# A change to a kernel

A Trainium2 kernel in raw Bass. Each change is traced through the code before it is run; then its result is given, and at the end why.

## The inputs

From the reference program:

~~~python
kernel_name = 'mk_decoder_preln_d1_seqx_r2_47ac77'
~~~

The reference program's inputs, by name, type and shape:

~~~text
x: float32 [16, 224, 512]
ctx_1024: float32 [16, 750, 512]
mask_1x1xSxS2_fk1: float32 [1, 1, 224, 750]
L0_attn_norm_w: float32 [512]
L0_attn_W_in: float32 [512, 2048]
L0_attn_conv_w: float32 [1024, 4]
L0_attn_conv_b: float32 [1024]
L0_attn_W_x: float32 [1024, 96]
L0_attn_W_dt: float32 [64, 1024]
L0_attn_b_dt: float32 [1024]
L0_attn_A_log: float32 [1024, 16]
L0_attn_D: float32 [1024]
L0_attn_W_out: float32 [1024, 512]
L0_xattn_Wq: float32 [512, 512]
L0_xattn_bq: float32 [512]
L0_xattn_Wk: float32 [512, 512]
L0_xattn_bk: float32 [512]
L0_xattn_Wv: float32 [512, 512]
L0_xattn_bv: float32 [512]
L0_xattn_Wo: float32 [512, 512]
L0_xattn_bo: float32 [512]
L0_ffn_w1: float32 [2048, 512]
L0_ffn_b1: float32 [2048]
L0_ffn_w2: float32 [512, 2048]
L0_ffn_b2: float32 [512]
~~~

## The kernel

This version passes the check below. Parts that the changes do not touch are left out, as marked.

~~~python
from contextlib import ExitStack
import numpy as np
import concourse.bass as bass
from concourse import mybir
P = 128
F32 = mybir.dt.float32
F32R = mybir.dt.float32r
ALU = mybir.AluOpType
ACT = mybir.ActivationFunctionType
AX_X = mybir.AxisListType.X
BANK = 512
EPS = 1e-5
NEG_INF_SCALE = -1e9
LOG1P_SMALL = 2.0 ** -8
class Memory:
    def __init__(self, nc, stack, prefix):
        self.nc, self.stack, self.prefix = nc, stack, prefix
    def sbuf(self, name, shape, dtype=F32):
        return self.stack.enter_context(self.nc.sbuf_tensor(self.prefix + name, shape, dtype))
# ... lines 20 to 22 left out
    def inside(self, name, shape, start, dtype=F32):
        return self.nc.alloc_sbuf_tensor_at(self.prefix + name, shape, dtype, offset=start)
# ... lines 25 to 33 left out
class Steps:
    def __init__(self, engine, sem):
        self.engine, self.sem, self.count = engine, sem, 0
    def after(self, instruction):
        instruction.then_inc(self.sem, 1)
        self.count += 1
    def settle(self):
        self.engine.wait_ge(self.sem, self.count)
class Shared:
    def __init__(self, mem, D, F):
        start = mem.arena("shared", [P, D // P, F])
        row = 4 * F
        def parts(name, first):
            return [mem.inside(f"{name}_{n}", [P, D // P, D], start + (first + r) * row, F32R)
                    for n, r in (("hi", 1), ("lo", 0))]
        self.w_in = [mem.inside(f"w_in{i}", [P, D // P, 2 * P], start + i * row // 2) for i in range(3)]
# ... lines 50 to 55 stand in the diff
    engine = steps.engine
    steps.after(engine.tensor_tensor(tmp, guess, guess, ALU.mult))
    steps.settle()
    steps.after(engine.tensor_tensor(tmp, tmp, value, ALU.mult))
    steps.settle()
    steps.after(engine.tensor_scalar(tmp, tmp, -0.5, 1.5, ALU.mult, ALU.add))
    steps.settle()
    return engine.tensor_tensor(out, tmp, guess, ALU.mult)
def mamba_phase(nc, t, x1_dram, bc_dram, du_dram, v_dram, mv1, wsum, shared):
    B, L, D = t["x"].shape
    TT = L // 2
    KD = D // P
    DI = t["W_out"].shape[0]
    M = DI // P
# ... lines 70 to 74 left out
    TAPS = t["conv_w"].shape[1]
    DA = 2
    RING = 8
    REPS = 3
    PAIRS = M // 2
    SLOTS = G4 * M
# ... lines 81 to 87 left out
    WINS = len(shared.w_in)
    KC = 125
    CHUNKS = t["ctxT"].shape[2] // KC
# ... lines 91 to 93 left out
    with ExitStack() as stack:
        mem = Memory(nc, stack, "a_")
# ... lines 96 to 104 left out
        ident = mem.sbuf("ident", [P, P])
# ... lines 106 to 119 left out
        hT = mem.sbuf("hT", [P, KD, L])
# ... lines 121 to 135 left out
        S = mem.semaphores(
            "weights", "w_out_in", "w_in0", "w_in1", "w_in2", "wk_in", "wv_in", "ctx0", "ctx1",
            "v_ps", "v", "v_out0", "v_out1",
            "xin0", "xin1", "xin2", "xin3", "xout0", "xout1", "xout2", "xout3", "piece", "bc_stored",
            "bc0", "bc1", "du_out", "rep0", "rep1", "rep2",
            "a_exp", "const", "log_small", "squares", "guess", "gain", "h", "res", "hT_ps", "hT", "x_ps", "z_ps",
# ... lines 142 to 158 left out
        def rows(buffer):
# ... lines 160 to 162 left out
        def tensor_program():
            freed = [None] * BANKS
            turn = [0]
            def take_bank(unit, sem, value):
# ... lines 167 to 192 left out
            def project(b, name, pair):
                pe.wait_ge(S["hT"], 2 * (b + 1))
                unit = in_unit(b, name, pair)
                pe.wait_ge(S[f"w_in{unit % WINS}"], 16 * (unit // WINS + 1))
# ... lines 197 to 259 left out
        def scalar_program():
            steps = Steps(act, S["act_step"])
            def decays(g):
# ... lines 263 to 269 left out
                for q in range(Q):
                    e = act.activation(rows(states[:, g % DA, :])[:, q, 1:ROW], rep[tile % REPS][:, j, 0, :], ACT.Exp,
                                       scale=a_neg[:, g % SLOTS, q:q + 1])
                e.then_inc(S["dA"], 1)
            def guess_rsqrt(b):
# ... lines 275 to 277 left out
                act.activation(guess[:], guess[:], ACT.Exp, scale=-0.5).then_inc(S["guess"], 1)
            def normalise(b):
# ... lines 280 to 282 left out
                for i in range(2):
                    act.activation(h[:, i, :], xt[b % XS][:, i, :], ACT.Identity, scale=rsqrt[:, 1, i:i + 1],
                                   bias=gain[:, 0, i:i + 1]).then_inc(S["h"], 1)
                act.wait_ge(S["h"], 2 * (b + 1))
                for i in range(2):
                    e = act.activation(xt[b % XS][:, i, :], xt[b % XS][:, i, :], ACT.Identity, scale=gain[:, 1, i:i + 1],
                                       bias=gain[:, 2, i:i + 1])
                e.then_inc(S["res"], 1)
            def keep_hT(b):
                if b:
                    act.wait_ge(S["z_ps"], PAIRS * b)
                for half in range(2):
                    act.wait_ge(S["hT_ps"], 2 * b + half + 1)
# ... lines 296 to 299 left out
                    e.then_inc(S["hT"], 1)
            def keep_v(b, c):
# ... lines 302 to 305 left out
                act.activation(v_out[n % 2][0:KC, :], work[0:KC, bank_of["v", b, c], :], ACT.Copy).then_inc(S["v"], 1)
            def last_tap(b, pair):
                bank = bank_of["x", b, pair]
                act.wait_ge(S["x_ps"], PAIRS * b + pair + 1)
                if b:
                    act.wait_ge(S["dt"], b)
                for j in range(2):
                    m = 2 * pair + j
                    tap = act.activation(conv[:, m, :], work[:, bank, j * L:(j + 1) * L], ACT.Identity,
                                         scale=conv_w[:, m, TAPS - 1:TAPS], bias=conv_b[:, m:m + 1])
                tap.then_inc(S["tap"], 1)
            def keep_z(b, pair):
                bank = bank_of["z", b, pair]
                act.wait_ge(S["z_ps"], PAIRS * b + pair + 1)
# ... lines 320 to 344 left out
            def softplus_parts(b, pair):
                n = PAIRS * b + pair
                cols = slice(2 * pair, 2 * pair + 2)
# ... lines 348 to 355 left out
                act.activation(view, conv[:, cols, :], ACT.Square, scale=3.0 ** -0.5,
                               bias=series_bias[:]).then_inc(S["square"], 1)
            def softplus_log(b, pair):
                n = PAIRS * b + pair
                cols = slice(2 * pair, 2 * pair + 2)
# ... lines 361 to 419 left out
        def vector_program():
# ... lines 421 to 445 left out
            def softplus_series(b, pair):
                cols = slice(2 * pair, 2 * pair + 2)
# ... lines 448 to 470 left out
            def add_y(turn_of):
# ... lines 472 to 475 left out
                dve.tensor_tensor(dst, dst, yps[:, 0:2 * L].rearrange("p (j l) -> p j l", j=2),
                                  ALU.add).then_inc(S["y"], 1)
            def add_residual(b, i):
                bank = bank_of["o", b, i]
                dve.wait_ge(S["o_ps"], 2 * b + i + 1)
                dve.wait_ge(S["res"], b + 1)
                dve.tensor_tensor(xt[b % XS][:, i, :], xt[b % XS][:, i, :], work[0:TT, bank, :],
                                  ALU.add).then_inc(S["sum"], 1)
# ... lines 484 to 487 left out
            def split_hi():
                dve.wait_ge(S["wk_in"], 16)
                dve.tensor_copy(shared.k[0][:], shared.raw_k[:]).then_inc(S["kv_hi"], 1)
# ... lines 491 to 522 left out
        def gpsimd_program():
            steps = Steps(pool, S["pool_step"])
            def squares_of(b):
# ... lines 526 to 530 left out
                pool.tensor_scalar(squares[:, 1, :], mv[:, :, 1], 1.0 + EPS, EPS * EPS, ALU.mult,
                                   ALU.add).then_inc(S["squares"], 1)
            def gains(b):
                pool.wait_ge(S["guess"], b + 1)
                pool.wait_ge(S["squares"], b + 1)
                if b:
                    pool.wait_ge(S["res"], b)
# ... lines 538 to 542 left out
            def inputs(g):
# ... lines 544 to 548 left out
                if g >= RING:
                    pool.wait_ge(S["y_ps"], (g - RING) // G4 + 1)
# ... lines 551 to 557 left out
            def softplus_sum(b):
                pool.wait_ge(S["part"], PAIRS * (b + 1))
                pool.wait_ge(S["log_part"], PAIRS * (b + 1))
                pool.tensor_tensor(dt, dt, conv[:], ALU.add).then_inc(S["dt"], 1)
# ... lines 562 to 566 left out
            def gate(b):
                pool.wait_ge(S["y"], PAIRS * (b + 1))
# ... lines 569 to 596 left out
        def sync_program():
# ... lines 598 to 636 left out
            def load_wk():
                for n in range(CHUNKS * B - 2, CHUNKS * B):
                    sp.wait_ge(S[f"v_out{n % 2}"], 16 * (n // 2 + 1))
                sp.dma_start(shared.raw_k[:], t["Wk"].rearrange("(k p) d -> p k d", p=P)).then_inc(S["wk_in"], 16)
            def load_w_in(b, name, pair):
                unit = in_unit(b, name, pair)
                if unit >= WINS:
                    before = unit - WINS
                    sp.wait_ge(S["z_ps" if before % 2 else "x_ps"], before // 2 + 1)
                first = 2 * pair * P + (DI if name == "z" else 0)
                sp.dma_start(w_in[unit % WINS][:],
                             t["W_in"].rearrange("(k p) m -> p k m", p=P)[:, :, first:first + 2 * P]
                             ).then_inc(S[f"w_in{unit % WINS}"], 16)
            def load_ctx(n):
                if n >= 2:
                    sp.wait_ge(S["v_ps"], 2 * (n - 1))
                b, first = n // (CHUNKS // 2), n % (CHUNKS // 2) * 2 * KC
# ... lines 654 to 656 left out
            def store_v(b, c):
                n = CHUNKS * b + c
                sp.wait_ge(S["v"], n + 1)
                sp.dma_start(v_dram[b, c * KC:(c + 1) * KC, :], v_out[n % 2][0:KC, :]).then_inc(S[f"v_out{n % 2}"], 16)
# ... lines 661 to 703 left out
def rstd_of_rows(act, steps, mem, S, mv, rstd):
    dve = steps.engine
    rows, tiles, _ = mv.shape
    var_eps, guess, tmp = (mem.sbuf(n, [rows, tiles]) for n in ("row_var", "row_guess", "row_tmp"))
    dve.tensor_scalar(var_eps[:], mv[:, :, 1], EPS, None, ALU.add).then_inc(S["row_var"], 1)
# ... lines 709 to 711 left out
    act.activation(guess[:], guess[:], ACT.Exp, scale=-0.5).then_inc(S["row_guess"], 1)
    dve.wait_ge(S["row_guess"], 1)
    newton_rsqrt(steps, rstd[:], guess[:], var_eps[:], tmp[:]).then_inc(S["rstd"], 1)
def attention_phase(nc, t, x1_dram, x2_dram, v_dram, mv_dram, mv1, mv2, shared):
    B, D, KEYS = t["ctxT"].shape
    L = x1_dram.shape[1]
    TT = L // 2
    KD = D // P
    HEADS = 16
    DH = D // HEADS
    GROUP = P // DH
    GROUPS = HEADS // GROUP
    SLOTS = HEADS
    KC = 125
    CHUNKS = KEYS // KC
    HALF = KEYS // 2
# ... lines 728 to 734 stand in the diff
    assert KC * CHUNKS == KEYS and CHUNKS % 2 == 0 and 2 * L <= BANK and HPAD <= BANK
    pe, act, dve, pool, sp = nc.tensor, nc.scalar, nc.vector, nc.gpsimd, nc.sync
    with ExitStack() as stack:
        mem = Memory(nc, stack, "b_")
        wk = shared.k
        wq = mem.sbuf("wq", [P, KD, D])
        wo = mem.sbuf("wo", [P, KD, D])
        bq = mem.sbuf("bq", [P, KD])
        bk = mem.sbuf("bk", [P, KD])
        bv = mem.sbuf("bv", [P, KD])
        bv_wide = mem.sbuf("bv_wide", [P, KD, TT])
        bo = mem.sbuf("bo", [P, D])
# ... lines 747 to 769 stand in the diff
        tps = mem.psum("tps", [P, 2, BANK])
        ups = mem.psum("ups", [P, 2, BANK])
# ... lines 772 to 790 stand in the diff
            def take_bank(unit, sem, value):
                bank = bank_of[unit] = count[0] % 2
                count[0] += 1
                if freed[bank] is not None:
                    pe.wait_ge(*freed[bank])
                freed[bank] = (S[sem], value)
                return bank
            def signal(unit, instruction):
                unit_of[unit] = unit_of.get("last", 0) + 1
                unit_of["last"] = unit_of[unit]
                instruction.then_inc(S["unit"], 1)
            def transpose_h(b, part):
                bank = take_bank(("hT", b, part), "hT", 2 * b + part + 1)
                pe.wait_ge(S["ln"], b + 1)
                for k2 in range(2):
                    for i in range(2):
                        mm = pe.transpose(ups[:, bank, k2 * L + i * TT:k2 * L + (i + 1) * TT],
                                          ln[:, i, (2 * part + k2) * P:(2 * part + k2 + 1) * P], ident[0:TT, 0:TT])
                signal(("hT", b, part), mm)
            def project_k(b, g, half):
                G = b * GROUPS + g
                bank = take_bank(("k", G, half), "k32", 2 * G + half + 1)
                pe.wait_ge(S["ctx_lo"], KD * (b + 1))
                cols = slice(half * HPAD, (half + 1) * HPAD)
                for n, (i, j) in enumerate(TERMS):
                    for k in range(KD):
                        mm = pe.matmul(ups[:, bank, 0:HPAD], wk[i][:, k, g * P:(g + 1) * P], ctx[j][:, k, cols],
                                       start=(n == 0 and k == 0), stop=(n == 2 and k == KD - 1))
                signal(("k", G, half), mm)
            def value_bias():
                bank = take_bank("bv", "bo", 1)
                pe.wait_ge(S["bv"], 1)
# ... lines 823 to 826 left out
                signal("bv", mm)
            def project_q(b, g):
                G = b * GROUPS + g
                bank = take_bank(("q", G, 0), "q32", G + 1)
                pe.wait_ge(S["hT"], 2 * (b + 1))
                if G == 0:
                    pe.wait_ge(S["wq_in"], 16)
                for k in range(KD):
                    mm = pe.matmul(ups[:, bank, 0:L], wq[:, k, g * P:(g + 1) * P], hT[:, k, :],
# ... lines 836 to 867 stand in the diff
                pe.wait_ge(S["rwide"], G + 1)
                for i in range(2):
                    mm = pe.matmul(ups[:, bank, i * TT:(i + 1) * TT], rwide[:, i].rearrange("p j d -> p (j d)"),
                                   ident[0:TT, 0:TT], start=True, stop=True)
                signal(("r", G, 0), mm)
            def weigh_v(b, g):
                G = b * GROUPS + g
                bank = take_bank(("pv", G, 0), "oT", G + 1)
                pe.wait_ge(S["pt_act"], 2 * GROUP * (G + 1))
                pe.wait_ge(S["pt_dve"], GROUP * (G + 1))
                pe.wait_ge(S[f"v{b % 2}"], 16 * (b // 2 + 1))
                for c in range(CHUNKS):
# ... lines 880 to 886 stand in the diff
                pe.wait_ge(S["oT"], GROUPS * (b + 1))
                for g in range(GROUPS):
                    mm = pe.matmul(ups[0:TT, bank, :], oT[b % 2][:, g, i * TT:(i + 1) * TT], wo[:, g, :],
                                   start=(g == 0), stop=(g == GROUPS - 1))
                signal(("o", b, i), mm)
# ... lines 892 to 902 stand in the diff
                        project_k(b, (at + 6) // 4, 0)
                    if -5 <= at < -5 + SLOTS and (at + 5) % 4 == 0:
# ... lines 905 to 927 stand in the diff
                if b:
                    act.wait_ge(S["unit"], unit_of["q", b * GROUPS - 1, 0])
                act.activation(hT[:, 2 * part:2 * part + 2, :],
                               ups[:, bank_of["hT", b, part], 0:2 * L].rearrange("p (k l) -> p k l", k=2),
                               ACT.Copy).then_inc(S["hT"], 1)
            def keep_k(G, half):
# ... lines 934 to 942 stand in the diff
                g = G % GROUPS
                act.wait_ge(S["unit"], unit_of["q", G, 0])
# ... lines 945 to 976 stand in the diff
                    act.wait_ge(S["oT"], G)
                act.activation(rb[:], ups[:, bank_of["r", G, 0], 0:L], ACT.Copy).then_inc(S["rb"], 1)
            def sign_w1(k):
# ... lines 980 to 995 stand in the diff
                        keep_k(b * GROUPS + (at + 6) // 4, 0)
                    if -5 <= at < -5 + SLOTS and (at + 5) % 4 == 0:
# ... lines 998 to 1014 stand in the diff
                if b:
                    dve.wait_ge(S["unit"], unit_of["hT", b - 1, 1])
                else:
                    dve.wait_ge(S["rstd"], 1)
                for i in range(2):
                    e = dve.tensor_scalar(ln[:, i, :], xt[b % 2][:, i, :], mv1[:, 2 * b + i, 0:1],
                                          rstd[:, 2 * b + i:2 * b + i + 1], ALU.subtract, ALU.mult)
                e.then_inc(S["ln"], 1)
            def split_ctx(b, k):
                n = b * KD + k
                dve.wait_ge(S[f"raw{n % RAWS}"], 16 * (n // RAWS + 1))
                if b:
                    dve.wait_ge(S["unit"], unit_of["k", b * GROUPS - 1, 1])
                dve.tensor_copy(ctx[0][:, k, :], raw[n % RAWS][:]).then_inc(S["ctx_hi"], 1)
            def widen_bv():
                dve.tensor_copy(bv_wide[:], bv[:].unsqueeze(2).broadcast_to([P, KD, TT])).then_inc(S["bv"], 1)
            def fold_bv():
# ... lines 1032 to 1074 stand in the diff
                if G:
                    dve.wait_ge(S["unit"], unit_of["r", G - 1, 0])
                steps.after(dve.reciprocal(rsum[:], esum[:, :, g * GROUP:(g + 1) * GROUP]))
                steps.settle()
                for i in range(2):
                    e = dve.tensor_copy(rwide[:, i], rsum[:, i, :].unsqueeze(2).broadcast_to([TT, GROUP, DH]))
                e.then_inc(S["rwide"], 1)
            def scale_o(b, g):
                G = b * GROUPS + g
                dve.wait_ge(S["pv"], G + 1)
                dve.wait_ge(S["rb"], G + 1)
                if b >= 2:
                    dve.wait_ge(S["unit"], unit_of["o", b - 2, 1])
                dve.tensor_tensor(oT[b % 2][:, g, :], ups[:, bank_of["pv", G, 0], 0:L], rb[:],
                                  ALU.mult).then_inc(S["oT"], 1)
            def add_residual(b, i):
                dve.wait_ge(S["unit"], unit_of["o", b, i])
                dve.wait_ge(S["res"], b + 1)
                dve.tensor_tensor(xt[b % 2][:, i, :], xt[b % 2][:, i, :], ups[0:TT, bank_of["o", b, i], :],
                                  ALU.add).then_inc(S["x2"], 1)
            def row_stats(b):
                dve.wait_ge(S["x2"], 2 * (b + 1))
                if b:
                    dve.wait_ge(S["stats"], b)
                for i in range(2):
                    e = dve.bn_stats(stats[:, i, :], xt[b % 2][:, i, :])
                e.then_inc(S["x2_read"], 1)
                dve.wait_ge(S["x2_read"], b + 1)
                for i in range(2):
                    e = dve.bn_aggr(mv2[:, 2 * b + i, :], stats[:, i, :])
                e.then_inc(S["stats"], 1)
# ... lines 1106 to 1125 stand in the diff
                    at = slot - b * SLOTS
                    if at in (-8, -7):
                        split_ctx(b, 2 * (at + 8))
# ... lines 1129 to 1142 stand in the diff
                        add_residual(b, 0)
                    if at == SLOTS + 7:
                        add_residual(b, 1)
        def gpsimd_program():
            last = []
            def in_order():
                if last:
                    pool.wait_ge(*last.pop())
            def split_ctx(b, k):
                n = b * KD + k
                pool.wait_ge(S["ctx_hi"], n + 1)
                if b:
                    pool.wait_ge(S["unit"], unit_of["k", b * GROUPS - 1, 1])
                in_order()
                pool.tensor_tensor(ctx[1][:, k, :], raw[n % RAWS][:], ctx[0][:, k, :].bitcast(F32),
                                   ALU.subtract).then_inc(S["ctx_lo"], 1)
                last.append((S["ctx_lo"], n + 1))
            def add_bo(b):
                pool.wait_ge(S["ln"], b + 1)
                in_order()
                if b == 0:
                    pool.wait_ge(S["bo"], 1)
                for i in range(2):
                    e = pool.tensor_tensor(xt[b % 2][:, i, :], xt[b % 2][:, i, :], bo[0:TT, :], ALU.add)
                e.then_inc(S["res"], 1)
                last.append((S["res"], b + 1))
            for slot in slots:
                for b in range(B):
                    at = slot - b * SLOTS
                    if at in (-8, -7):
                        split_ctx(b, 2 * (at + 8))
                        split_ctx(b, 2 * (at + 8) + 1)
                    if at == -6:
                        add_bo(b)
        def sync_program():
            def load_x1(b):
                if b >= 2:
                    sp.wait_ge(S[f"xout{b % 2}"], 16 * (b // 2))
                    sp.wait_ge(S["x2_read"], b - 1)
                sp.dma_start(xt[b % 2][:], x1_dram[b].rearrange("(i p) d -> p i d", p=TT)).then_inc(S[f"xin{b % 2}"], 16)
            def load_ctx(b, k):
                n = b * KD + k
                if n >= RAWS:
                    sp.wait_ge(S["ctx_lo"], n - RAWS + 1)
                sp.dma_start(raw[n % RAWS][:, 0:KEYS],
                             t["ctxT"][b].rearrange("(k p) s -> p k s", p=P)[:, k, :]).then_inc(S[f"raw{n % RAWS}"], 16)
# ... lines 1189 to 1195 left out
            def load_v(b):
                if b >= 2:
                    sp.wait_ge(S["pv"], GROUPS * (b - 1))
                sp.dma_start(v[b % 2][:], v_dram[b].rearrange("(c p) d -> p c d", p=KC)).then_inc(S[f"v{b % 2}"], 16)
            def load_w1():
                sp.wait_ge(S["unit"], unit_of["k", B * GROUPS - 1, 1])
                sp.dma_start(shared.raw_1[:], t["w1T"].rearrange("(k p) f -> p k f", p=P)).then_inc(S["w1_in"], 16)
            sp.wait_ge(S["pads"], RAWS)
            for slot in slots:
                if slot == N_ALL - 6:
# ... lines 1206 to 1221 left out
        for tile in raw:
            dve.memset(tile[:, KEYS:KPAD], 0.0).then_inc(S["pads"], 1)
# ... lines 1224 to 1227 left out
        act.dma_start(bo[:], t["bo"].partition_broadcast(P)).then_inc(S["rows"], 16)
# ... lines 1229 to 1237 left out
def ffn_phase(nc, t, x2_dram, mv_dram, out, wsum, shared):
    B, L, D = x2_dram.shape
    TILES = 4
    T = TILES * P
    STEPS = B * L // T
    KD = D // P
    F = t["w1"].shape[0]
    FT = F // P
# ... lines 1246 to 1248 left out
    with ExitStack() as stack:
        mem = Memory(nc, stack, "c_")
        s1 = shared.s1
        place = mem.arena("w2", [P, FT, D])
# ... lines 1253 to 1255 left out
        ident = mem.sbuf("ident", [P, P])
# ... lines 1257 to 1264 left out
        ln = mem.sbuf("ln", [P, TILES, D])
        hT = [[mem.sbuf(f"hT{i}_{n}", [P, KD, T], F32R) for n in ("hi", "lo")] for i in range(2)]
# ... lines 1267 to 1269 left out
        tps = mem.psum("tps", [P, BANK])
        fps = mem.psum("fps", [P, 3, BANK])
        ops = mem.psum("ops", [P, TILES, BANK])
        S = mem.semaphores(
            "weights", *(f"w2_{a}" for a in range(KD)), "xin0", "xin1", "xin2", "xout0", "xout1", "xout2",
            "mv_in", "row_var", "row_log", "row_guess", "rstd", "alpha1", "const", "alpha2_ps", "alpha2", "sign",
            "ln", "res", "h_ps", "h_hi", "h_lo", "f_ps", "gelu", "g_hi", "g_lo", "o_ps", "o_tile", "prod", "sum",
            "dve_step")
# ... lines 1278 to 1283 left out
        def tensor_program():
# ... lines 1285 to 1290 left out
            def transpose_h(c, k):
                pe.wait_ge(S["ln"], c + 1)
# ... lines 1293 to 1338 left out
        def scalar_program():
# ... lines 1340 to 1344 left out
            def keep_h(c, k):
# ... lines 1346 to 1348 left out
                act.activation(hT[c % 2][0][:, k, :], tps[:, 0:T], ACT.Copy).then_inc(S["h_hi"], 1)
            def gelu(n):
# ... lines 1351 to 1354 left out
                act.activation(g32[n % 2][:], fps[:, n % 3, 0:T], ACT.Gelu, scale=alpha1[:, f:f + 1],
                               bias=b1[:, f:f + 1]).then_inc(S["gelu"], 1)
# ... lines 1357 to 1365 left out
        def vector_program(steps):
            dve.wait_ge(S["weights"], 16 * 3)
            dve.tensor_scalar(alpha1[:], wsum[:, 0:FT], 1.0 / D, None, ALU.mult).then_inc(S["alpha1"], 1)
            dve.tensor_reduce(alpha2[:], wsum[:, FT:].rearrange("p (r c) -> p r c", c=F // D), AX_X,
                              ALU.add).then_inc(S["const"], 1)
# ... lines 1371 to 1376 left out
            dve.tensor_copy(alpha2_row[:], tps[:, 0:D]).then_inc(S["alpha2"], 1)
            dve.wait_ge(S["alpha2"], 1)
            dve.wait_ge(S["rstd"], 1)
            def normalise(c):
# ... lines 1381 to 1387 left out
                e.then_inc(S["ln"], 1)
            def split_h(c, k):
                hi, lo = hT[c % 2]
                dve.wait_ge(S["h_hi"], c * KD + k + 1)
                dve.tensor_tensor(lo[:, k, :], tps[:, 0:T], hi[:, k, :].bitcast(F32), ALU.subtract).then_inc(S["h_lo"], 1)
# ... lines 1393 to 1416 left out
        def gpsimd_program():
            pool.wait_ge(S["weights"], 16 * 3)
            def add_b2(c):
                pool.wait_ge(S["ln"], c + 1)
                for i in range(TILES):
                    e = pool.tensor_tensor(xt[c % 3][:, i, :], xt[c % 3][:, i, :], b2[:], ALU.add)
                e.then_inc(S["res"], 1)
            def split_g(n):
                hi, lo = gT[n % (LAG + 1)]
                pool.wait_ge(S["g_hi"], n + 1)
                pool.tensor_tensor(lo[:], g32[n % 2][:], hi[:].bitcast(F32), ALU.subtract).then_inc(S["g_lo"], 1)
            def add_out(c):
                pool.wait_ge(S["res"], c + 1)
                for i in range(TILES):
                    m = c * TILES + i
                    pool.wait_ge(S["prod"], m + 1)
                    pool.tensor_tensor(xt[c % 3][:, i, :], xt[c % 3][:, i, :], prod[m % 2][:],
                                       ALU.add).then_inc(S["sum"], 1)
# ... lines 1435 to 1473 left out
def decoder_layer(nc, t, out):
    B, L, D = t["x"].shape
    TT = L // 2
    N = (t["W_x"].shape[1] - t["W_dt"].shape[0]) // 2
    F = t["w1"].shape[0]
# ... lines 1479 to 1484 left out
    with ExitStack() as stack:
        mem = Memory(nc, stack, "")
# ... lines 1487 to 1489 left out
        shared = Shared(mem, D, F)
# ... lines 1491 to 1493 left out
def kernel(**inputs):
# ... lines 1495 to 1508 left out
    arrays = {"x": i["x"], "ctxT": i["ctx_1024"].transpose(0, 2, 1), "mask": i["mask_1x1xSxS2_fk1"][0, 0],
              "ident": np.eye(P, dtype=np.float32), "fold": np.tile(np.eye(32, dtype=np.float32), (4, 1)), **mamba, **xattn, **ffn}
# ... lines 1511 to 1518 left out
~~~

## The check

Each version is built for the chip and then run in the instruction-level simulator with its race detector on. The run must end, and the outputs must be finite and agree with the reference within bounds. A version can fail by a data race, a semaphore race, a deadlock, NaN or inf, wrong values, a read of memory that it has not written, or a refusal by the build. The simulator fills memory that was never written with NaN and refuses most reads of bytes that still belong to an earlier tile.

## Change 1, to the kernel above

~~~diff
--- before.py
+++ after.py
@@ -50,6 +50,7 @@
         self.v_out = [mem.inside(f"v_out{i}", [P, D], start + (6 + i) * row // 4) for i in range(2)]
         self.wv = mem.inside("wv", [P, D // P, D], start + 2 * row)
         self.ctx = [mem.inside(f"ctx{i}", [P, D // P, D // 2], start + (6 + i) * row // 2) for i in range(2)]
+        self.spare = start + 2 * row
         self.raw_k, self.k = mem.inside("raw_k", [P, D // P, D], start), parts("wk", 0)
         self.raw_1, self.s1 = mem.inside("raw_w1", [P, D // P, F], start), mem.inside("s1", [P, D // P, F], start, F32R)
 def newton_rsqrt(steps, out, guess, value, tmp):
@@ -728,7 +729,6 @@
     HPAD = HALF + HALF % 2
     KPAD = 2 * HPAD
     PAIRS = CHUNKS // 2
-    RING = GROUP + 1
     RAWS = 4
     SCALE = float(DH) ** -0.5
     N_ALL = B * SLOTS
@@ -747,23 +747,22 @@
         ident = mem.sbuf("ident", [P, P])
         mask = mem.sbuf("mask", [TT, 2, KEYS])
         rstd = mem.sbuf("rstd", [TT, 2 * B])
-        raw = [mem.sbuf(f"raw{i}", [P, KPAD]) for i in range(RAWS)]
+        raw = [mem.inside(f"raw{i}", [P, KPAD], shared.spare + 4 * i * KPAD) for i in range(RAWS)]
         ctx = [mem.sbuf(f"ctx_{n}", [P, KD, KPAD], F32R) for n in ("hi", "lo")]
         k32 = [mem.sbuf(f"k32_{i}", [P, KPAD]) for i in range(2)]
         q32 = [mem.sbuf(f"q32_{i}", [P, L]) for i in range(2)]
-        k_stack = [mem.sbuf(f"k_stack{j}", [P, KPAD], F32R) for j in range(GROUP)]
-        q_stack = [mem.sbuf(f"q_stack{j}", [P, L], F32R) for j in range(GROUP)]
         v = [mem.sbuf(f"v{i}", [KC, CHUNKS, D]) for i in range(2)]
         xt = [mem.sbuf(f"xt{i}", [TT, 2, D]) for i in range(2)]
         ln = mem.sbuf("ln", [TT, 2, D])
         stats = mem.sbuf("stats", [TT, 2, 6])
         hT = mem.sbuf("hT", [P, KD, L])
-        sc = [mem.sbuf(f"sc{i}", [TT, 2, KEYS]) for i in range(2)]
-        nmax = mem.sbuf("nmax", [TT, 2, HEADS])
+        sc = [mem.sbuf(f"sc{i}", [TT, GROUP, KEYS]) for i in range(2)]
+        half_min = mem.sbuf("half_min", [TT, 2, GROUP])
+        nmax = mem.sbuf("nmax", [TT, 2, GROUP])
         esum = mem.sbuf("esum", [TT, 2, HEADS])
         rsum = mem.sbuf("rsum", [TT, 2, GROUP])
         rwide = mem.sbuf("rwide", [TT, 2, GROUP, DH])
-        pT = [mem.sbuf(f"pT{i}", [KC, CHUNKS, L]) for i in range(RING)]
+        pT = [mem.sbuf(f"pT{i}", [KC, 2, GROUP * CHUNKS, TT]) for i in range(2)]
         rb = mem.sbuf("rb", [P, L])
         oT = [mem.sbuf(f"oT{i}", [P, GROUPS, L]) for i in range(2)]
         sps = mem.psum("sps", [P, 4, BANK])
@@ -772,19 +771,19 @@
         S = mem.semaphores(
             "weights", "wq_in", "rows", "mask_in", "wo_in", "w1_in", *(f"raw{i}" for i in range(RAWS)),
             "xin0", "xin1", "xout0", "xout1", "pads", "row_var", "row_log", "row_guess", "rstd",
-            "ln", "res", "unit", "hT", "ctx_hi", "ctx_lo", "k32", "q32", "v0", "v1", "bv", "bo", "k_hi", "k_lo", "k_again",
-            "q_hi", "q_lo", "s_ps", "stacks", "bq", "mask", "ttr", "exp", "t_ps", "pt_act", "pt_dve",
+            "ln", "res", "unit", "hT", "ctx_hi", "ctx_lo", "k32", "q32", "v0", "v1", "bv", "bo",
+            "s_ps", "bq", "mask", "ttr", "nmax", "exp", "t_ps", "pt_act", "pt_dve",
             "rwide", "rb", "pv", "oT", "x2", "x2_read", "stats", "stats_out", "dve_step")
         TERMS = ((0, 0), (0, 1), (1, 0))
         slots = range(-13, B * SLOTS + SLOTS // 2 + 1)
         unit_of, bank_of = {}, {}
-        def heads_before(G):
-            return GROUP * (G - 1)
-        def quadrant(n, turn):
-            start = (n + turn) % GROUP * DH
-            return slice(start, start + DH)
         def pairs_of(tile):
             return tile // PAIRS, tile % PAIRS
+        def place(m, pair):
+            first = m % 2 * 2 * CHUNKS + 4 * pair
+            return pT[m // GROUP % 2][:, m // 2 % 2, first:first + 4, :]
+        def transposed(tile):
+            return tps[0:KC, tile % 2, 0:4 * TT].rearrange("p (c l) -> p c l", c=4)
         def tensor_program():
             freed = [None, None]
             count = [0]
@@ -836,32 +835,30 @@
                                    start=(k == 0), stop=(k == KD - 1))
                 signal(("q", G, 0), mm)
             def scores(n):
-                pe.wait_ge(S["k_hi"], n + 1)
-                pe.wait_ge(S["k_lo"], n + 1)
-                pe.wait_ge(S["k_again"], n + 1)
-                pe.wait_ge(S["q_hi"], n + 1)
-                pe.wait_ge(S["q_lo"], n + 1)
-                for i in range(2):
-                    if n:
-                        pe.wait_ge(S["ttr"], 2 * (n - 1) + i + 1)
-                    for half in range(2):
-                        mm = pe.matmul(sps[0:TT, 2 * i + half, 0:HPAD], q_stack[n % GROUP][:, i * TT:(i + 1) * TT],
-                                       k_stack[n % GROUP][:, half * HALF:half * HALF + HPAD], start=True, stop=True)
-                    mm.then_inc(S["s_ps"], 1)
-            def transpose_p(n, pair):
-                tile = n * PAIRS + pair
-                pe.wait_ge(S["exp"], 2 * (n + 1))
+                G, i, half = n // GROUP, n // 2 % 2, n % 2
+                pe.wait_ge(S["k32"], 2 * (G + 1))
+                pe.wait_ge(S["q32"], G + 1)
+                if n:
+                    pe.wait_ge(S["ttr"], GROUP * n)
+                for j in range(GROUP):
+                    rows = slice(j * DH, (j + 1) * DH)
+                    mm = pe.matmul(sps[0:TT, j, 0:HALF], q32[G % 2][rows, i * TT:(i + 1) * TT],
+                                   k32[G % 2][rows, half * HALF:(half + 1) * HALF], start=True, stop=True)
+                mm.then_inc(S["s_ps"], 1)
+            def transpose_p(m, pair):
+                tile = m * PAIRS + pair
+                pe.wait_ge(S["exp"], 2 * m + (1 if pair == 0 else 2))
                 if tile >= 2:
-                    m, before = pairs_of(tile - 2)
+                    n, before = pairs_of(tile - 2)
                     if before == 1:
-                        pe.wait_ge(S["pt_dve"], m + 1)
+                        pe.wait_ge(S["pt_dve"], n + 1)
                     else:
-                        pe.wait_ge(S["pt_act"], 2 * m + before // 2 + 1)
-                for c2 in range(2):
-                    c = 2 * pair + c2
-                    for i in range(2):
-                        mm = pe.transpose(tps[0:KC, tile % 2, c2 * L + i * TT:c2 * L + (i + 1) * TT],
-                                          sc[n % 2][:, i, c * KC:(c + 1) * KC], ident[0:TT, 0:TT])
+                        pe.wait_ge(S["pt_act"], 2 * n + before // 2 + 1)
+                for c in range(4):
+                    head, chunk = divmod(4 * pair + c, CHUNKS)
+                    mm = pe.transpose(tps[0:KC, tile % 2, c * TT:(c + 1) * TT],
+                                      sc[m // 2 % 2][:, 2 * (m % 2) + head, chunk * KC:(chunk + 1) * KC],
+                                      ident[0:TT, 0:TT])
                 mm.then_inc(S["t_ps"], 1)
             def spread_sums(G):
                 bank = take_bank(("r", G, 0), "rb", G + 1)
@@ -880,7 +877,7 @@
                     for j in range(GROUP):
                         mm = pe.matmul(ups[j * DH:(j + 1) * DH, bank, 0:L],
                                        v[b % 2][:, c, (g * GROUP + j) * DH:(g * GROUP + j + 1) * DH],
-                                       pT[(G * GROUP + j) % RING][:, c, :], start=(c == 0), stop=(c == CHUNKS - 1))
+                                       pT[G % 2][:, :, j * CHUNKS + c, :], start=(c == 0), stop=(c == CHUNKS - 1))
                 mm.then_inc(S["pv"], 1)
             def out_proj(b, i):
                 bank = take_bank(("o", b, i), "x2", 2 * b + i + 1)
@@ -892,11 +889,11 @@
             pe.wait_ge(S["weights"], 16 * 4)
             value_bias()
             for slot in slots:
-                before = 1 <= slot <= N_ALL
+                before = 2 <= slot <= N_ALL + 1
                 if 0 <= slot < N_ALL:
                     scores(slot)
                 if before:
-                    transpose_p(slot - 1, 0)
+                    transpose_p(slot - 2, 0)
                 for b in range(B):
                     at = slot - b * SLOTS
                     if -6 <= at < -6 + SLOTS and (at + 6) % 4 == 0:
@@ -905,23 +902,23 @@
                         project_k(b, (at + 5) // 4, 1)
                     if -4 <= at < -4 + SLOTS and (at + 4) % 4 == 0:
                         project_q(b, (at + 4) // 4)
-                    if 5 <= at < 5 + SLOTS and (at - 5) % 4 == 0:
-                        weigh_v(b, (at - 5) // 4)
+                    if 6 <= at < 6 + SLOTS and (at - 6) % 4 == 0:
+                        weigh_v(b, (at - 6) // 4)
                 if before:
-                    transpose_p(slot - 1, 1)
+                    transpose_p(slot - 2, 1)
                 for b in range(B):
                     at = slot - b * SLOTS
                     if at == -5:
                         transpose_h(b, 0)
                         transpose_h(b, 1)
-                    if 5 <= at < 5 + SLOTS and (at - 5) % 4 == 0:
-                        spread_sums(b * GROUPS + (at - 5) // 4)
+                    if 6 <= at < 6 + SLOTS and (at - 6) % 4 == 0:
+                        spread_sums(b * GROUPS + (at - 6) // 4)
                     if at == SLOTS + 4:
                         out_proj(b, 0)
                     if at == SLOTS + 7:
                         out_proj(b, 1)
                 if before:
-                    transpose_p(slot - 1, 2)
+                    transpose_p(slot - 2, 2)
         def scalar_program():
             def keep_hT(b, part):
                 act.wait_ge(S["unit"], unit_of["hT", b, part])
@@ -934,9 +931,7 @@
                 g = G % GROUPS
                 act.wait_ge(S["unit"], unit_of["k", G, half])
                 if G >= 2:
-                    act.wait_ge(S["k_lo"], heads_before(G))
-                    act.wait_ge(S["k_hi"], heads_before(G))
-                    act.wait_ge(S["k_again"], heads_before(G))
+                    act.wait_ge(S["s_ps"], GROUP * (G - 1))
                 act.activation(k32[G % 2][:, half * HPAD:(half + 1) * HPAD], ups[:, bank_of["k", G, half], 0:HPAD],
                                ACT.Identity, bias=bk[:, g:g + 1]).then_inc(S["k32"], 1)
             def keep_q(G):
@@ -945,32 +940,25 @@
                 if G == 0:
                     act.wait_ge(S["bq"], 1)
                 if G >= 2:
-                    act.wait_ge(S["q_lo"], heads_before(G))
+                    act.wait_ge(S["s_ps"], GROUP * (G - 1))
                 act.activation(q32[G % 2][:], ups[:, bank_of["q", G, 0], 0:L], ACT.Identity, bias=bq[:, g:g + 1],
                                scale=SCALE).then_inc(S["q32"], 1)
-            def stack_k_again(n):
-                G = n // GROUP
-                act.wait_ge(S["k32"], 2 * (G + 1))
-                if n >= GROUP:
-                    act.wait_ge(S["s_ps"], 2 * (n - GROUP + 1))
-                act.activation(k_stack[n % GROUP][quadrant(n, 2), :], k32[G % 2][quadrant(n, 0), :],
-                               ACT.Copy).then_inc(S["k_again"], 1)
-            def exponentials(n):
-                h = n % HEADS
-                for i in range(2):
-                    act.wait_ge(S["ttr"], 2 * n + i + 1)
-                    if n >= HEADS:
-                        act.wait_ge(S["rwide"], n // GROUP - GROUPS + 1)
-                    act.activation(sc[n % 2][:, i, :], sc[n % 2][:, i, :], ACT.Exp, scale=-1.0,
-                                   bias=nmax[:, i, h:h + 1], accum_out=esum[:, i, h:h + 1]).then_inc(S["exp"], 1)
-            def keep_pT(n, pair):
-                tile = n * PAIRS + pair
+            def exponentials(m):
+                G, block = m // GROUP, m // 2
+                act.wait_ge(S["nmax"], block + 1)
+                if G >= GROUPS:
+                    act.wait_ge(S["rwide"], G - GROUPS + 1)
+                for j in range(2 * (m % 2), 2 * (m % 2) + 2):
+                    head = G % GROUPS * GROUP + j
+                    act.activation(sc[block % 2][:, j, :], sc[block % 2][:, j, :], ACT.Exp, scale=-1.0,
+                                   bias=nmax[:, block % 2, j:j + 1],
+                                   accum_out=esum[:, block % 2, head:head + 1]).then_inc(S["exp"], 1)
+            def keep_pT(m, pair):
+                tile = m * PAIRS + pair
                 act.wait_ge(S["t_ps"], tile + 1)
-                if n >= RING:
-                    act.wait_ge(S["pv"], (n - RING) // GROUP + 1)
-                act.activation(pT[n % RING][:, 2 * pair:2 * pair + 2, :],
-                               tps[0:KC, tile % 2, 0:2 * L].rearrange("p (c l) -> p c l", c=2),
-                               ACT.Copy).then_inc(S["pt_act"], 1)
+                if m >= 2 * GROUP:
+                    act.wait_ge(S["pv"], m // GROUP - 1)
+                act.activation(place(m, pair), transposed(tile), ACT.Copy).then_inc(S["pt_act"], 1)
             def keep_sums(G):
                 act.wait_ge(S["unit"], unit_of["r", G, 0])
                 if G:
@@ -980,16 +968,14 @@
                 act.wait_ge(S["w1_in"], 16)
                 act.activation(shared.s1[:, k, :], shared.raw_1[:, k, :], ACT.Sign)
             for slot in slots:
-                before = 1 <= slot <= N_ALL
+                before = 2 <= slot <= N_ALL + 1
                 if slot == -6:
                     act.dma_start(mask[:], t["mask"].rearrange("(i p) k -> p i k", p=TT)).then_inc(S["mask_in"], 16)
-                    act.wait_ge(S["stacks"], 2 * GROUP)
                 if slot - N_ALL - 3 in range(KD):
                     sign_w1(slot - N_ALL - 3)
                 if before:
-                    keep_pT(slot - 1, 0)
-                if 0 <= slot < N_ALL:
-                    exponentials(slot)
+                    exponentials(slot - 2)
+                    keep_pT(slot - 2, 0)
                 for b in range(B):
                     at = slot - b * SLOTS
                     if -6 <= at < -6 + SLOTS and (at + 6) % 4 == 0:
@@ -998,17 +984,15 @@
                         keep_k(b * GROUPS + (at + 5) // 4, 1)
                     if -4 <= at < -4 + SLOTS and (at + 4) % 4 == 0:
                         keep_q(b * GROUPS + (at + 4) // 4)
-                if 0 <= slot + 2 < N_ALL:
-                    stack_k_again(slot + 2)
                 for b in range(B):
                     at = slot - b * SLOTS
                     if at == -5:
                         keep_hT(b, 0)
                         keep_hT(b, 1)
-                    if 5 <= at < 5 + SLOTS and (at - 5) % 4 == 0:
-                        keep_sums(b * GROUPS + (at - 5) // 4)
+                    if 6 <= at < 6 + SLOTS and (at - 6) % 4 == 0:
+                        keep_sums(b * GROUPS + (at - 6) // 4)
                 if before:
-                    keep_pT(slot - 1, 2)
+                    keep_pT(slot - 2, 2)
         def vector_program(steps):
             def normalise(b):
                 dve.wait_ge(S[f"xin{b % 2}"], 16 * (b // 2 + 1))
@@ -1032,43 +1016,29 @@
                 dve.wait_ge(S["unit"], unit_of["bv"])
                 dve.wait_ge(S["rows"], 16)
                 dve.tensor_tensor(bo[0:TT, :], bo[0:TT, :], ups[0:TT, bank_of["bv"], :], ALU.add).then_inc(S["bo"], 1)
-            def stack_head(n):
-                G = n // GROUP
-                ks, qs, k, q = k_stack[n % GROUP], q_stack[n % GROUP], k32[G % 2], q32[G % 2]
-                rows = quadrant(n, 0)
-                dve.wait_ge(S["k32"], 2 * (G + 1))
-                if n >= GROUP:
-                    dve.wait_ge(S["s_ps"], 2 * (n - GROUP + 1))
-                dve.tensor_copy(ks[rows, :], k[rows, :]).then_inc(S["k_hi"], 1)
-                dve.wait_ge(S["q32"], G + 1)
-                steps.after(dve.tensor_copy(qs[rows, :], q[rows, :]))
-                dve.tensor_copy(qs[quadrant(n, 1), :], q[rows, :]).then_inc(S["q_hi"], 1)
-                dve.wait_ge(S["k_hi"], n + 1)
-                dve.tensor_tensor(ks[quadrant(n, 1), :], k[rows, :], ks[rows, :].bitcast(F32),
-                                  ALU.subtract).then_inc(S["k_lo"], 1)
-                steps.settle()
-                dve.tensor_tensor(qs[quadrant(n, 2), :], q[rows, :], qs[rows, :].bitcast(F32),
-                                  ALU.subtract).then_inc(S["q_lo"], 1)
             def negate_and_mask(n):
-                h = n % HEADS
+                block, half = n // 2, n % 2
+                cols = slice(half * HALF, (half + 1) * HALF)
+                dve.wait_ge(S["s_ps"], n + 1)
                 if n == 0:
                     dve.wait_ge(S["mask"], 1)
-                if n >= 2:
-                    dve.wait_ge(S["t_ps"], (n - 1) * PAIRS)
-                for i in range(2):
-                    dve.wait_ge(S["s_ps"], 2 * n + i + 1)
+                if half == 0 and block >= 2:
+                    dve.wait_ge(S["t_ps"], 2 * PAIRS * (block - 1))
+                for j in range(GROUP):
                     dve.tensor_tensor_reduce(
-                        out=sc[n % 2][:, i, :].rearrange("p (a k) -> p a k", a=2),
-                        in0=sps[0:TT, 2 * i:2 * i + 2, 0:HALF],
-                        in1=mask[:, i, :].rearrange("p (a k) -> p a k", a=2), scale=-1.0, scalar=3.0e38,
-                        op0=ALU.add, op1=ALU.min, accum_out=nmax[:, i, h:h + 1]).then_inc(S["ttr"], 1)
-            def keep_pT(n):
-                tile = n * PAIRS + 1
+                        out=sc[block % 2][:, j, cols], in0=sps[0:TT, j, 0:HALF], in1=mask[:, block % 2, cols],
+                        scale=-1.0, scalar=3.0e38, op0=ALU.add, op1=ALU.min,
+                        accum_out=half_min[:, half, j:j + 1]).then_inc(S["ttr"], 1)
+                if half:
+                    dve.wait_ge(S["ttr"], GROUP * (n + 1))
+                    dve.tensor_tensor(nmax[:, block % 2, :], half_min[:, 0, :], half_min[:, 1, :],
+                                      ALU.min).then_inc(S["nmax"], 1)
+            def keep_pT(m):
+                tile = m * PAIRS + 1
                 dve.wait_ge(S["t_ps"], tile + 1)
-                if n >= RING:
-                    dve.wait_ge(S["pv"], (n - RING) // GROUP + 1)
-                dve.tensor_copy(pT[n % RING][:, 2:4, :],
-                                tps[0:KC, tile % 2, 0:2 * L].rearrange("p (c l) -> p c l", c=2)).then_inc(S["pt_dve"], 1)
+                if m >= 2 * GROUP:
+                    dve.wait_ge(S["pv"], m // GROUP - 1)
+                dve.tensor_copy(place(m, 1), transposed(tile)).then_inc(S["pt_dve"], 1)
             def invert_sums(b, g):
                 G = b * GROUPS + g
                 dve.wait_ge(S["exp"], 2 * GROUP * (G + 1))
@@ -1106,20 +1076,17 @@
             dve.wait_ge(S["weights"], 16 * 4)
             widen_bv()
             for slot in slots:
-                before = 1 <= slot <= N_ALL
+                before = 2 <= slot <= N_ALL + 1
                 if slot == -6:
                     fold_bv()
                     dve.tensor_scalar(bq[:], bq[:], SCALE, None, ALU.mult).then_inc(S["bq"], 1)
-                    for tile in (*k_stack, *q_stack):
-                        dve.memset(tile[:].bitcast(F32), 0.0).then_inc(S["stacks"], 1)
-                    dve.wait_ge(S["stacks"], 2 * GROUP)
                 if slot == -1:
                     dve.wait_ge(S["mask_in"], 16)
                     dve.tensor_scalar(mask[:], mask[:], NEG_INF_SCALE, None, ALU.mult).then_inc(S["mask"], 1)
                 for b in range(B):
                     at = slot - b * SLOTS
-                    if 6 <= at < 6 + SLOTS and (at - 6) % 4 == 0:
-                        scale_o(b, (at - 6) // 4)
+                    if 7 <= at < 7 + SLOTS and (at - 7) % 4 == 0:
+                        scale_o(b, (at - 7) // 4)
                 if 0 <= slot < N_ALL:
                     negate_and_mask(slot)
                 for b in range(B):
@@ -1129,14 +1096,12 @@
                         split_ctx(b, 2 * (at + 8) + 1)
                     if at == -6:
                         normalise(b)
-                    if 5 <= at < 5 + SLOTS and (at - 5) % 4 == 0:
-                        invert_sums(b, (at - 5) // 4)
+                    if 6 <= at < 6 + SLOTS and (at - 6) % 4 == 0:
+                        invert_sums(b, (at - 6) // 4)
                     if at == SLOTS + 8:
                         row_stats(b)
-                if 0 <= slot + 2 < N_ALL:
-                    stack_head(slot + 2)
                 if before:
-                    keep_pT(slot - 1)
+                    keep_pT(slot - 2)
                 for b in range(B):
                     at = slot - b * SLOTS
                     if at == SLOTS + 4:
~~~

### Trace

1. The diff in order.
   - `Shared.spare = start + 2 * row`. `RING` goes. `raw` moves into the shared arena.
   - `k_stack` and `q_stack` go. `sc` becomes `[TT, GROUP, KEYS]`; `half_min` is new; `nmax` shrinks; `pT` becomes two `[KC, 2, GROUP * CHUNKS, TT]`.
   - Semaphores for the stacks go and `nmax` is added. `place` and `transposed` are new.
   - `scores` reads `q32`/`k32` directly, four row tiles into four `sps` banks, one `s_ps` increment per n.
   - `transpose_p`, `keep_pT` and `exponentials` are re-indexed and run at slot-2.
   - `weigh_v`, `spread_sums`, `keep_sums` and `invert_sums` move from at 5 to 6; `scale_o` moves from 6 to 7.
   - `keep_k`/`keep_q` now wait on `s_ps >= GROUP * (G - 1)`.
   - `stack_head`, `stack_k_again` and the memsets go.

2. Sizes. Three pairs per unit give `CHUNKS` = 6, `KEYS` = 750, `HALF` = 375, `HPAD` = 376, `KPAD` = 752. With D = 512, `GROUP` = 4, `GROUPS` = 4, `SLOTS` = 16 and `DH` = 32. With F = 2048, row = 4 * F = 8192 and the arena is 32768 bytes.

3. Does `raw` collide in the arena? It takes bytes 16384 to 28416. `parts("wk", 0)` holds rows 0 and 1, below it. `raw_1` covers everything, but `load_w1` waits for the last `project_k` unit, which waited `S["ctx_lo"], KD * (b + 1)`, the last read of `raw`. The boundary to the mamba phase is in left-out lines. Within this phase the reuse is ordered.

4. `scores` data. `keep_k` writes columns 0..375 and 376..751; `scores` reads 0..374 and 375..749 after `k32 >= 2 * (G + 1)`, so both halves exist. Plain F32 operands start at partitions 0, 32, 64, 96. The Trainium skill's PSUM page forbids different row tiles in one bank at once; here each j has its own bank. Bank reuse waits `ttr >= GROUP * n`: for n = 1 that is 4, all four reads of n = 0.

5. Index check of P transposed. For m = 1, pair 2: `first` = 12 + 8 = 20, heads `divmod(8..11, 6)` = head 1, chunks 2..5, global head 3, index 3*6+2 = 20. This matches `j * CHUNKS + c`. Four blocks of TT fit a bank, since 2L <= 512. Whether the moving operand `[KC, 2, TT]` against the flat `0:L` output is accepted is not shown; the element counts agree.

6. `sc` reuse: block 2 waits `t_ps >= 6`, the tiles of m = 0 and 1, which read block 0. `nmax` reuse is covered by the same wait. `pT`: m = 8 waits `pv >= 1`, the reader of group 0.

7. `half_min[:, 0, :]` is read by the `nmax` instruction at n = 1 and rewritten at n = 2. Waits in between: `s_ps >= 3`, whose producer waited `ttr >= 8`, and no wait on `nmax`. Order rests on the Vector queue being strict FIFO with a flush between instructions. The skill's warning about that flush concerns a read after a write; for a write after a read it does not say. This stays a small open risk.

8. Does the new `s_ps` wait in `keep_k` fit the slot schedule? `keep_k(G, 0)` runs in ACT slot 4G-6 and waits `s_ps >= 4(G-1)`. That value comes from `scores(4G-5)`, issued by PE in slot 4G-5, one slot later. The removed waits counted stacks made two slots ahead, so they were met earlier. PE must therefore get from slot 4G-6 to `scores(4G-5)` without needing `k32` from this `keep_k`.

9. G = 2, slot 2. ACT waits `s_ps >= 4`. PE in slot 2 does `scores(2)`, the transposes of m = 0 and `project_k(0, 2, 0)`. `transpose_p(0, 2)` needs `pt_act >= 1`, which ACT gave at slot 2 before `keep_k`. Slot 3 begins with `scores(3)`, needing `ttr >= 12` from DVE slot 2. It runs, `s_ps` = 4, and ACT goes on.

10. G = 3, slot 6. Here `at` = 6 meets both `(at + 6) % 4 == 0` with g = 3 and the shifted `(at - 6) % 4 == 0` with g = 0. Counting `take_bank` calls modulo 2:
    - bv 0, k0/0 1, k0/1 0, hT0 1, hT1 0, q0 1
    - k1/0 0, k1/1 1, q1 0
    - k2/0 1, k2/1 0, q2 1
    - slot 6: k3/0 0, pv0 1, r0 0

    The pv bank's earlier tenant is q2, freed by `q32 >= 3`; `keep_q(2)` at slot 4 needed only `s_ps >= 4`, so that passes. The r0 bank's tenant is k3/0, with `freed` = (`k32`, 2*3+0+1 = 7).

11. PE in slot 6 thus reaches `spread_sums(0)` and `pe.wait_ge(S["k32"], 7)`. The seventh increment is `keep_k(3, 0)` on ACT. ACT in slot 6 runs `exponentials(4)` and `keep_pT(4, 0)`, then `keep_k(3, 0)`, whose `act.wait_ge(S["s_ps"], GROUP * (G - 1))` needs 8. PE has issued `scores(0)` to `scores(6)`: `s_ps` is at most 7. `scores(7)` stands in slot 7, behind the blocked wait.

12. Can another engine break it? `s_ps` is incremented only in `scores`, on PE; `k32` only in `keep_k`, on ACT. Both queues hold in order. Before the change r was taken at at = 5, an odd slot before k3/0, so the two never met. Earlier PE waits in slot 6 are met: `exp >= 10` comes before ACT's block, and tile 11's `pt_act` 8 comes from slot 5. The cycle closes on every schedule.

13. Weighing. The certain fault is the PE/ACT cycle in slot 6: `k32 >= 7` waits for `s_ps >= 8`, which waits for PE past that point. The `half_min` rewrite at n = 2 comes earlier but is only a same-queue write after read, and no page makes it unsafe. The forecast is that the run hangs in the attention phase.

Verdict before the run: it deadlocks (chance of passing: 4 in 100).

### Result

The version failed with a data race.

~~~text
RaceCondition: Single-core race (core 0)
WRITE(b_half_min) without proper synchronization with prior op READ(b_half_min) which is DVE instruction #1684, but this WRITE is only synchronized with DVE instructions through #1683.
Prior Instruction I-32126 : DVE TensorTensor wait:S[b_ttr]>=8 out=[dt.float32@b_nmax_set:[[8, 112], [1, 4]]] in=[dt.float32@b_half_min_set:[[8, 112], [1, 4]], dt.float32@b_half_min_set+4:[[8, 112], [1, 4]]] op=AluOpType.min  update:S[b_nmax]++1
Current Instruction I-32128 : DVE TENSOR_TENSOR_REDUCE_ADD_MIN wait:S[b_s_ps]>=3 out=[dt.float32@b_sc1_set:[[3000, 112], [1, 375]], dt.float32@b_half_min_set:[[8, 112], [1, 1]]] in=[dt.float32@b_sps_set:[[2048, 112], [1, 375]], dt.float32@b_mask_set+750:[[1500, 112], [1, 375]], 300000000000000000000000000000000000000, -1] isa_opcode=174 verify=True op_name=TENSOR_TENSOR_REDUCE_ADD_MIN rd1_en=True subdim=0 shape=CustomDveShape.TTSS imm2=0.0 row=1 perf_max=0 stateful=False 
~~~

## Trying a fix

Step 7 names this pair: instruction #1684, the `nmax` minimum of n = 1, reads `b_half_min`, and the n = 2 reduction waits only `b_s_ps` >= 3. A wait on `nmax` is owed. Steps 8 to 12 hold a second fault: half 0 of k must run a slot later.

~~~diff
--- before.py
+++ after.py
@@ -897,6 +897,6 @@
                 for b in range(B):
                     at = slot - b * SLOTS
-                    if -6 <= at < -6 + SLOTS and (at + 6) % 4 == 0:
-                        project_k(b, (at + 6) // 4, 0)
+                    if -5 <= at < -5 + SLOTS and (at + 5) % 4 == 0:
+                        project_k(b, (at + 5) // 4, 0)
                     if -5 <= at < -5 + SLOTS and (at + 5) % 4 == 0:
                         project_k(b, (at + 5) // 4, 1)
@@ -979,6 +979,6 @@
                 for b in range(B):
                     at = slot - b * SLOTS
-                    if -6 <= at < -6 + SLOTS and (at + 6) % 4 == 0:
-                        keep_k(b * GROUPS + (at + 6) // 4, 0)
+                    if -5 <= at < -5 + SLOTS and (at + 5) % 4 == 0:
+                        keep_k(b * GROUPS + (at + 5) // 4, 0)
                     if -5 <= at < -5 + SLOTS and (at + 5) % 4 == 0:
                         keep_k(b * GROUPS + (at + 5) // 4, 1)
@@ -1023,4 +1023,6 @@
                 if n == 0:
                     dve.wait_ge(S["mask"], 1)
+                if half == 0 and block:
+                    dve.wait_ge(S["nmax"], block)
                 if half == 0 and block >= 2:
                     dve.wait_ge(S["t_ps"], 2 * PAIRS * (block - 1))
~~~

The wait for `nmax` >= block orders each rewrite of `half_min` after its reader. `keep_k(G, 0)` now runs in slot 4G-5, where PE issues `scores(4G-5)` first, so `s_ps` >= 4(G-1) is met. Recounted banks: r0 follows q2, and k3/0 follows pv0, freed by `scale_o` at the start of slot 7. No memory is added. The left-out sync lines and the arena's phase boundary remain the risk, and they weigh moderately. Chance of passing: 80 in 100.

The patched version passed the check.

The run confirms that the two edits together pass; it was not run on a chip. The `nmax` wait cures the race. Moving half 0 breaks the traced cycle, but no run showed that hang or tested the move alone. "half 0 of k must run a slot later" is too strong: a third `k32` buffer with a looser wait would break it too, if it fits. The patch gives up projecting half 0 one slot ahead of half 1.

## Why change 1 failed

The deciding rule comes from the message: for this checker, a write after a read on the Vector engine, with no drain or barrier between the two, needs a completed semaphore chain that reaches the reader or a later compute instruction of its engine. Before the change there was no `half_min`; one reduction over both halves wrote a head's own `nmax` column.

The second fault's rule, from the code: a wait must not need an increment that stands behind it in a queue it blocks. Stacks made two slots ahead kept this before.

On a chip the harm of the race is unclear. The Trainium skill's PSUM page calls the Vector queue strict FIFO, and its Vector page describes a flush, with a warning measured for a read after a write.

The trace in hindsight. Step 7 found the exact pair and chain, then left it as "a small open risk" because "Order rests on the Vector queue being strict FIFO with a flush". Step 13 ranked it below the hang with "no page makes it unsafe". It was assumed that queue order satisfies the race detector. The printed code argued otherwise: `row_stats` waits `S["stats"], b` before `bn_stats` rewrites the buffer that the previous `bn_aggr` read, which is the same write after read on the same queue, ordered by semaphore. Step 13 rightly noted that the rewrite at n = 2 comes before slot 6, but both steps missed that this checker reports the gap, so that it decides the result.

Steps 8 to 12 recount correctly. That hang was not run, since the race stopped the run first. The added `nmax` wait does not break that cycle; in the patched version the move of `project_k` and `keep_k` for half 0 to slot 4G-5 does, because `scores(4G-5)` stands ahead of that `project_k` in PE's queue.

To carry over. When a small scratch buffer is added that one DVE instruction reads and a later one rewrites, with no drain or barrier between, follow the writer's waits to an increment by the reader or by a later compute instruction of the reader's engine; a chain that ends at the instruction before the reader fails this checker. Rank such a gap by the slot where it is first met.
